# A change to a kernel

A Trainium2 kernel in Tile for eight cores. Each change is traced through the code before it is run; then its result is given, and at the end why.

## The inputs

From the reference program:

~~~python
kernel_name = 'mk_sandwich_d1_jaxref_r8_1efdc5'
~~~

The reference program's inputs, by name, type and shape, before any split over the cores:

~~~text
L0_attn_in_sequence_bwc: bfloat16 [2, 2048, 128]
L0_attn_projection_1nck: bfloat16 [1, 16, 128, 8]
L0_attn_halves: bfloat16 [16, 28]
L0_attn_diagonals_nk: bfloat16 [16, 8]
L0_attn_mixer_w: bfloat16 [128, 128]
L0_attn_mixer_b: bfloat16 [128]
L0_ffn_gate_w: bfloat16 [8, 128]
L0_ffn_beta: bfloat16 [8]
L0_ffn_gate_proj_w: bfloat16 [8, 128, 256]
L0_ffn_up_proj_w: bfloat16 [8, 128, 256]
L0_ffn_down_proj_w: bfloat16 [8, 256, 128]
L0_ffn_shared_gate_w: bfloat16 [1, 128, 256]
L0_ffn_shared_up_w: bfloat16 [1, 128, 256]
L0_ffn_shared_down_w: bfloat16 [1, 256, 128]
~~~

## The kernel

This version passes the check below.

~~~python
from contextlib import ExitStack
import ml_dtypes
import numpy as np
import concourse.bass as bass
from concourse import mybir
from concourse.libnrt import PhysicalAddress, get_dma_mask_from_physical
from concourse.replica_groups import logical_to_physical_core_id
A = mybir.AluOpType
F = mybir.ActivationFunctionType
X = mybir.AxisListType.X
bf = mybir.dt.bfloat16
f32 = mybir.dt.float32
E = mybir.EngineType
EPS = 1e-5
LAG = 16
KSEL = 2
CHUNKS = ((0,), (1,), (2,), (3,))
NC = len(CHUNKS)
TIE = 1e-6
def input_shard_spec():
    return {"L0_attn_in_sequence_bwc": ("core_a", ("core_b", "hbm"), None)}
def _consts():
    mask = np.kron(np.eye(16), np.ones((8, 8))).astype(np.float32)
    sym = np.zeros((8, 8, 36), np.float32)
    iu, ju = np.triu_indices(8, 1)
    for n, (i, j) in enumerate(zip(iu, ju)):
        sym[i, j, n] = 1
        sym[j, i, n] = 1
    for d in range(8):
        sym[d, d, 28 + d] = 1
    sym = np.tile(sym.reshape(8, 288), (16, 1))
    tie = np.tile(-TIE / 2 * np.arange(8, dtype=np.float32), (128, 1))
    s3 = np.zeros((128, 2), np.float32)
    s3[:, 1] = 1
    s3[1] = (1, -1)
    return np.concatenate([mask, sym, tie, s3], 1).astype(ml_dtypes.bfloat16)
def kernel(tc, ins, outs):
    nc = tc.nc
    x = ins["L0_attn_in_sequence_bwc"]
    out = outs[0]
    c1_d = nc.inline_tensor(_consts(), name="c1")
    V, S, P, T = nc.vector, nc.scalar, nc.gpsimd, nc.tensor
    mm = T.matmul
    with ExitStack() as es:
        sb = es.enter_context(tc.sbuf_pool(name="sb", bufs=1))
        wk = es.enter_context(tc.sbuf_pool(name="wk", bufs=2))
        fw = {
            n: es.enter_context(tc.sbuf_pool(name="f" + n, bufs=b)) for n, b in (("sg", 19), ("hh", 7), ("xet", 8))
        }
        psg = es.enter_context(tc.psum_pool(name="psg", bufs=2))
        psu = es.enter_context(tc.psum_pool(name="psu", bufs=2))
        psm = es.enter_context(tc.psum_pool(name="psm", bufs=2))
        psa = es.enter_context(tc.psum_pool(name="psa", bufs=1))
        es.enter_context(tc.manual_schedule(engines={E.PE, E.DVE, E.Activation, E.SP, E.Pool}))
        def pst(tag, shape, dt=f32):
            pool = {"pg": psg, "pu": psu, "pm": psm, "aa": psa, "ab": psa}[tag]
            return pool.tile(shape, dt, name=tag)
        def sbt(shape, dt, name):
            return sb.tile(shape, dt, name=name)
        def bc(ap, n):
            return ap.rearrange("p (t o) -> p t o", o=1).to_broadcast([128, ap.shape[1], n])
        xs = sbt([128, 4, 128], bf, "xs")
        nc.sync.dma_start(out=xs[:, 0:2], in_=x[0, 0:256].rearrange("(p t) c -> p t c", t=2))
        q = sbt([128, 16, 8], bf, "q")
        nc.sync.dma_start(out=q[:], in_=ins["L0_attn_projection_1nck"][0].rearrange("n c k -> c n k"))
        for i in range(2):
            nc.sync.dma_start(
                out=xs[64 * i : 64 * i + 64, 2:4],
                in_=x[0, 256:512].rearrange("(j a i) c -> i a j c", j=2, i=2)[i],
            )
        c1t = sbt([128, 426], bf, "c1t")
        nc.sync.dma_start(out=c1t[:], in_=c1_d[:, :])
        msk, sym, tie, s3 = c1t[:, 0:128], c1t[:, 128:416], c1t[:, 416:424], c1t[0:3, 424:426]
        hd = sbt([128, 36], bf, "hd")
        hv = ins["L0_attn_halves"][:, :].rearrange("n (o i) -> n o i", o=1).to_broadcast([16, 8, 28])
        dv = ins["L0_attn_diagonals_nk"][:, :].rearrange("n (o i) -> n o i", o=1).to_broadcast([16, 8, 8])
        nc.sync.dma_start(out=hd[:, 0:28], in_=hv)
        nc.sync.dma_start(out=hd[:, 28:36], in_=dv)
        gwt = sbt([128, 8], bf, "gwt")
        nc.sync.dma_start(out=gwt[:], in_=ins["L0_ffn_gate_w"][:, :].rearrange("e c -> c e"))
        wm = sbt([128, 128], bf, "wm")
        nc.sync.dma_start(out=wm[:], in_=ins["L0_attn_mixer_w"][:, :])
        bcol = sbt([128, 1], bf, "bcol")
        nc.sync.dma_start(out=bcol[:], in_=ins["L0_attn_mixer_b"][:].rearrange("(c o) -> c o", o=1))
        betat = sbt([128, 8], bf, "betat")
        nc.sync.dma_start(out=betat[:], in_=ins["L0_ffn_beta"][:].partition_broadcast(128))
        wg = sbt([128, 9, 256], bf, "wg")
        wu = sbt([128, 9, 256], bf, "wu")
        wd = sbt([128, 9, 2, 128], bf, "wd")
        nc.sync.dma_start(out=wg[:, 8], in_=ins["L0_ffn_shared_gate_w"][0])
        nc.sync.dma_start(out=wu[:, 8], in_=ins["L0_ffn_shared_up_w"][0])
        nc.sync.dma_start(out=wd[:, 8], in_=ins["L0_ffn_shared_down_w"][0].rearrange("(p j) h -> p j h", j=2))
        def load_experts(w, name, h):
            e = slice(h * 4, h * 4 + 4)
            pat = "e (p j) h -> p e j h" if w is wd else "e h m -> h e m"
            kw = {"j": 2} if w is wd else {}
            return nc.sync.dma_start(out=w[:, e], in_=ins[f"L0_ffn_{name}_proj_w"][e].rearrange(pat, **kw))
        warm = sbt([128, 128], bf, "warm")
        V.memset(warm[:], 0.5)
        idf = sbt([128, 128], f32, "idf")
        V.memset(idf[:], 0.0)
        P.affine_select(
            out=idf[:], in_=idf[:], compare_op=A.not_equal, fill=1.0, base=0,
            pattern=[[-1, 128]], channel_multiplier=1,
        )
        dum = sbt([128, 2], f32, "dum")
        V.memset(dum[:], 1.0)
        epst = sbt([128, 1], f32, "epst")
        V.memset(epst[:], EPS)
        nhalf = sbt([128, 4], f32, "nhalf")
        V.memset(nhalf[:], -0.5)
        S.activation(dum[:, 0:1], dum[:, 1:2], F.Sqrt)
        pid = nc.vector.partition_id()
        base = (pid // 4) * 4
        idt = sbt([128, 128], bf, "idt")
        V.tensor_copy(idt[:], idf[:])
        idb = idt[:]
        jg = sbt([128, 144], bf, "jg")
        V.tensor_scalar(jg[:, 0:128], idf[:], -1.0 / 128, None, A.add)
        jc = jg[:, 0:128]
        def keep_warm(tile, n):
            for _ in range(n):
                mm(tile, warm[:], warm[:], start=True, stop=True)
        dt0 = pst("ab", [128, 128])
        keep_warm(dt0[:], 18)
        cw = sbt([128, 4, 128], bf, "cw")
        P.memset(cw[:], 0.0)
        sall = sbt([128, 8, 8], f32, "sall")
        och = [sbt([128, len(ts), 128], bf, f"och{c}") for c, ts in enumerate(CHUNKS)]
        every = [sbt([(128, 64, 64)[i], 8, 2, 128], bf, f"ev{i}") for i in range(3)]
        cc = es.enter_context(
            tc.collective(
                replica_groups=[list(range(8))], shared_outs=[sall[:]] + [ev[:] for ev in every], sems=1 + NC
            )
        )
        xt = sbt([128, 4, 128], bf, "xt")
        st = sbt([128, 4, 6], f32, "st")
        mv = sbt([128, 4, 2], f32, "mv")
        for h in range(2):
            px = pst("pm", [128, 2, 128], bf)
            for i in range(2):
                T.transpose(px[:, i], xs[:, 2 * h + i], idb)
            if h == 0:
                S.copy(xt[:, 0:2], px[:])
                keep_warm(dt0[:], 5)
                qf = q[:].rearrange("c n k -> c (n k)")
                pq = pst("pu", [128, 128])
                mm(pq[:], jc, qf, start=True, stop=True)
                qhl = sbt([128, 2, 128], bf, "qhl")
                S.copy(qhl[:, 0], pq[:])
                pqt = pst("pu", [128, 128])
                mm(pqt[:], qf, jc, start=True, stop=True)
        S.copy(xt[:, 2:4], px[:])
        m1, v1 = mv[:, :, 0], mv[:, :, 1]
        v1e = sbt([128, 4], f32, "v1e")
        rr1 = sbt([128, 4], f32, "rr1")
        for h in range(2):
            ts = slice(2 * h, 2 * h + 2)
            V.bn_stats(st[:, 2 * h], xs[:, 2 * h])
            if h:
                V.tensor_tensor(qhl[:, 1], pq[:], qhl[:, 0], A.subtract)
            V.bn_stats(st[:, 2 * h + 1], xs[:, 2 * h + 1])
            for t in (2 * h, 2 * h + 1):
                V.bn_aggr(mv[:, t], st[:, t])
            V.tensor_scalar(v1e[:, ts], v1[:, ts], EPS, None, A.add)
            V.reciprocal(rr1[:, ts], v1e[:, ts])
        r1 = sbt([128, 4], f32, "r1")
        sd1 = sbt([128, 4], f32, "sd1")
        for ts in (slice(0, 2), slice(2, 4)):
            S.activation(r1[:, ts], rr1[:, ts], F.Sqrt)
        mp = sbt([128, 8, 36], bf, "mp")
        P.tensor_tensor(
            mp[:],
            sym.rearrange("p (j i) -> p j i", j=8),
            hd[:].rearrange("p (o i) -> p o i", o=1).to_broadcast([128, 8, 36]),
            A.mult,
        )
        pz = [pst("pg", [128, 2, 128]), pst("pg", [128, 1, 128]), pst("aa", [128, 1, 128])]
        zs = sbt([128, 4, 128], bf, "zs")
        for p, ts in zip((pz[:1], pz[1:]), ((0, 1), (2, 3))):
            for k in range(2):
                for t in ts:
                    mm(
                        p[(t - ts[0]) % len(p)][:, t if t < 2 else 0], xt[:, t], qhl[:, k],
                        start=(k == 0 and t != 1), stop=(k == 1 and t != 0),
                    )
        V.tensor_tensor(zs[:, 0:2], pz[0][:], bc(r1[:, 0:2], 128), A.mult)
        S.activation(zs[:, 2], pz[1][:, 0], F.Copy, scale=r1[:, 2:3])
        V.tensor_scalar(zs[:, 3], pz[2][:, 0], r1[:, 3:4], None, A.mult)
        S.activation(sd1[:], v1e[:], F.Sqrt)
        qct = sbt([128, 128], f32, "qct")
        S.copy(qct[:], pqt[:])
        sd3 = sbt([128, 4, 3], bf, "sd3")
        P.tensor_copy(sd3[:, :, 0], sd1[:])
        P.tensor_copy(sd3[:, :, 1], sd3[:, :, 0])
        P.tensor_tensor(sd3[:, :, 2], sd1[:], sd3[:, :, 0], A.subtract)
        keep_warm(dt0[:], 6)
        pt = pst("pm", [128, 128])
        for t in range(4):
            mm(pt[:], zs[:, t], zs[:, t], start=(t == 0), stop=(t == 3))
        keep_warm(dt0[:], 8)
        m8 = sbt([128, 8], f32, "m8")
        V.tensor_reduce(m8[:], mp[:], X, A.add)
        tm = sbt([128, 128], f32, "tm")
        V.tensor_tensor(tm[:], pt[:], msk, A.mult)
        sc = sbt([128, 8], f32, "sc")
        V.tensor_reduce(sc[:], tm[:].rearrange("p (n l) -> p l n", n=16), X, A.add)
        mbd = sbt([128, 16, 8], f32, "mbd")
        P.tensor_tensor(
            mbd[:],
            msk.rearrange("p (n l) -> p n l", n=16),
            m8[:].rearrange("p (o l) -> p o l", o=1).to_broadcast([128, 16, 8]),
            A.mult,
        )
        inc = cc.remote_dma_broadcast_einops(
            sall[:], sc[:], remote_sem=cc.sems[0], repeat="R p f -> S p R f"
        )
        cc.wait_inc(cc.sems[0], inc, acquire=[sall[:]])
        pgc = pst("pu", [128, 8])
        mm(pgc[:], jc, gwt[:], start=True, stop=True)
        S.activation(jg[:, 128:136], pgc[:], F.Copy, scale=0.5)
        V.scalar_tensor_tensor(jg[:, 136:144], pgc[:], 0.5, jg[:, 128:136], A.mult, A.subtract)
        psd = pst("aa", [3, 4, 128], bf)
        for t in range(4):
            T.transpose(psd[:, t], sd3[:, t], idb)
        sdt = sbt([3, 4, 128], bf, "sdt")
        S.copy(sdt[:], psd[:])
        e1 = sbt([128, 4], f32, "e1")
        P.tensor_scalar(e1[:], v1e[:], EPS, None, A.mult)
        bt = sbt([128, 8], f32, "bt")
        V.scalar_tensor_tensor(bt[:], betat[:], 0.5, tie, A.mult, A.add)
        pqm = pst("pu", [128, 128])
        mm(pqm[:], mbd[:].rearrange("p n l -> p (n l)"), qct[:], start=True, stop=True)
        keep_warm(dt0[:], 5)
        qmt = sbt([128, 128], f32, "qmt")
        S.copy(qmt[:], pqm[:])
        pw = pst("pu", [128, 136])
        mm(pw[:], wm[:], jg[:, 0:136], start=True, stop=False)
        mm(pw[:, 128:136], wm[:], jg[:, 136:144], start=False, stop=True)
        wma = sbt([128, 136], f32, "wma")
        S.copy(wma[:], pw[:])
        pb = pst("pu", [3, 136])
        s3f = sbt([3, 2], f32, "s3f")
        P.tensor_copy(s3f[:], s3)
        bh = sbt([3, 136], bf, "bh")
        b3c = bcol[:].to_broadcast([128, 3])
        mm(pb[:], b3c, jg[:, 0:136], start=True, stop=False)
        mm(pb[:, 128:136], b3c, jg[:, 136:144], start=False, stop=True)
        keep_warm(dt0[:], 3)
        S.copy(bh[:], pb[:])
        ssum = sbt([128, 8], f32, "ssum")
        ssum_i = V.tensor_reduce(ssum[:], sall[:, bass.ds(base, 4), :].rearrange("p r l -> p l r"), X, A.add)
        for h in range(2):
            for w, name in ((wg, "gate"), (wu, "up"), (wd, "down")):
                tc.add_manual_dep(
                    load_experts(w, name, h).ins,
                    ssum_i.ins.name,
                    mybir.DependencyInfo(mybir.DependencyClass.Sync, mybir.DependencyReason.DATA),
                    reason="exchange first",
                )
        sbd = sbt([128, 16, 8], f32, "sbd")
        V.tensor_tensor(
            sbd[:],
            msk.rearrange("p (n l) -> p n l", n=16),
            ssum[:].rearrange("p (o l) -> p o l", o=1).to_broadcast([128, 16, 8]),
            A.mult,
        )
        bs = sbt([3, 136], f32, "bs")
        V.tensor_scalar(bs[:], bh[:], s3f[:, 1:2], None, A.mult)
        b3 = sbt([3, 136], bf, "b3")
        V.scalar_tensor_tensor(b3[:], pb[:], s3f[:, 0:1], bs[:], A.mult, A.add)
        pv = pst("pm", [128, 136])
        mm(pv[:], sbd[:].rearrange("p n l -> p (n l)"), wma[:], start=True, stop=True)
        vv = sbt([128, 136], f32, "vv")
        S.copy(vv[:], pv[:])
        keep_warm(dt0[:], 6)
        pw2 = pst("pm", [128, 136])
        mm(pw2[:], qmt[:], vv[:], start=True, stop=True)
        pu_ = [pst(t, [128, 128]) for t in ("pg", "pu", "aa", "ab")]
        for t in range(4):
            mm(pu_[t][:], sdt[:, t], b3[:, 0:128], start=True, stop=False)
        dt2 = pst("pg", [128, 128])
        keep_warm(dt2[:], 3)
        w2 = sbt([128, 2, 136], bf, "w2")
        S.copy(w2[:, 0], pw2[:])
        V.tensor_tensor(w2[:, 1], pw2[:], w2[:, 0], A.subtract)
        pug = pst("pm", [128, 4, 8])
        for k in range(2):
            for t in range(4):
                mm(pu_[t][:], xt[:, t], w2[:, k, 0:128], start=False, stop=(k == 1))
        for t in range(4):
            for k in range(2):
                mm(pug[:, t], xt[:, t], w2[:, k, 128:136], start=(t == 0 and k == 0), stop=False)
        for t in range(4):
            mm(pug[:, t], sdt[:, t], b3[:, 128:136], start=False, stop=(t == 3))
        pxg = pst("pm", [128, 4, 8])
        for t in range(4):
            for k in range(2):
                mm(
                    pxg[:, t], xt[:, t], jg[:, 128 + 8 * k : 136 + 8 * k],
                    start=(t == 0 and k == 0), stop=(t == 3 and k == 1),
                )
        keep_warm(dt2[:], 20)
        ss = sbt([128, 4], f32, "ss")
        c2 = sbt([128, 4], f32, "c2")
        def square(t):
            ja = wk.tile([128, 128], f32, name="ja")
            S.activation(ja[:], pu_[t][:], F.Square, scale=128**-0.5, accum_out=ss[:, t : t + 1])
        def cov(t):
            jb = wk.tile([128, 128], f32, name="jb")
            V.scalar_tensor_tensor(
                jb[:], pu_[t][:], 1.0 / 64, xs[:, t], A.mult, A.mult, accum_out=c2[:, t : t + 1]
            )
        t4 = {n: sbt([128, 4], f32, n) for n in ("a4", "ra", "g1", "g2", "p4", "v3", "rv", "r2", "r3")}
        a4, ra, g1, g2, p4, v3, rv, r2, r3 = (t4[n] for n in ("a4", "ra", "g1", "g2", "p4", "v3", "rv", "r2", "r3"))
        xg, lg, lh, lr, lb, mx, sel, th = (
            sbt([128, 4, 8], f32, n) for n in ("xg", "lg", "lh", "lr", "lb", "mx", "sel", "th")
        )
        y1 = sbt([128, 4, 128], f32, "y1")
        x2 = sbt([128, 4, 128], bf, "x2")
        h, B = slice(0, 1), slice(1, 4)
        def make_y1(t):
            V.scalar_tensor_tensor(y1[:, t], pu_[t][:], r2[:, t : t + 1], xs[:, t], A.mult, A.add)
        def make_x2(eng, t):
            eng.tensor_scalar(x2[:, t], y1[:, t], m1[:, t : t + 1], r3[:, t : t + 1], A.subtract, A.mult)
        xb = [None] * NC
        def make_xt(c):
            pxt = pst("pg" if c == 0 else "pm", [128, 128], bf)
            T.transpose(pxt[:], x2[:, c], idb)
            if c == 0:
                keep_warm(dt2[:], 6)
            return pxt
        def make_xb(c, pxt=None):
            pxt = pxt or make_xt(c)
            xb[c] = sbt([128, 1, 128], bf, f"xb{c}")
            (V.tensor_copy if c < 1 else S.copy)(xb[c][:, 0], pxt[:])
        square(0)
        cov(2)
        V.tensor_tensor(a4[:, h], ss[:, h], e1[:, h], A.add)
        cov(3)
        V.reciprocal(ra[:, h], a4[:, h])
        square(1)
        square(2)
        S.activation(r2[:, h], ra[:, h], F.Sqrt)
        square(3)
        S.copy(xg[:], pxg[:])
        cov(0)
        V.scalar_tensor_tensor(g2[:, h], ss[:, h], ra[:, h], v1e[:, h], A.mult, A.add)
        cov(1)
        V.scalar_tensor_tensor(v3[:, h], c2[:, h], r2[:, h], g2[:, h], A.mult, A.add)
        V.tensor_tensor(a4[:, B], ss[:, B], e1[:, B], A.add)
        V.reciprocal(rv[:, h], v3[:, h])
        S.activation(r3[:, h], rv[:, h], F.Sqrt)
        V.reciprocal(ra[:, B], a4[:, B])
        S.activation(r2[:, B], ra[:, B], F.Sqrt)
        S.activation(dum[:, 0:1], dum[:, 1:2], F.Silu)
        P.tensor_tensor(g1[:, B], ss[:, B], ra[:, B], A.mult)
        P.tensor_tensor(g2[:, B], g1[:, B], v1e[:, B], A.add)
        make_y1(0)
        V.scalar_tensor_tensor(lg[:, 0], pug[:, 0], r2[:, h], xg[:, 0], A.mult, A.add)
        make_x2(V, 0)
        S.activation(th[:, 0], lg[:, 0], F.Tanh, scale=r3[:, h])
        V.tensor_tensor(p4[:, B], c2[:, B], r2[:, B], A.mult)
        V.scalar_tensor_tensor(lb[:, 0], lg[:, 0], r3[:, h], bt[:], A.mult, A.add)
        V.tensor_tensor(v3[:, B], p4[:, B], g2[:, B], A.add)
        for ts in (slice(1, 2), slice(2, 4)):
            P.tensor_tensor(r3[:, ts], v3[:, ts], nhalf[:, ts], A.pow)
        make_xb(0)
        V.max(mx[:, 0], lb[:, 0])
        V.tensor_tensor(lh[:, B], pug[:, B], bc(r2[:, B], 8), A.mult)
        V.tensor_scalar(sel[:, 0], lb[:, 0], mx[:, 0, 1:2], None, A.is_ge)
        make_y1(1)
        P.tensor_tensor(lg[:, B], lh[:, B], xg[:, B], A.add)
        P.tensor_tensor(lr[:, B], lg[:, B], bc(r3[:, B], 8), A.mult)
        P.tensor_tensor(
            lb[:, B], lr[:, B], bt[:].rearrange("p (o e) -> p o e", o=1).to_broadcast([128, 3, 8]), A.add
        )
        split = (((8,), (0, 1), (2, 3), (4, 5), (6, 7)), ((8, 0), (1, 2), (3, 4), (5, 6), (7,)))
        steps = [(c, es_) for c in range(NC) for es_ in split[c // 2]]
        steps[4], steps[5] = steps[5], steps[4]
        NS = len(steps)
        first = {c: min(n for n in range(NS) if steps[n][0] == c) for c in range(NC)}
        last = {c: max(n for n in range(NS) if steps[n][0] == c) for c in range(NC)}
        sgs, pus, xes, hhs = {}, {}, {}, {}
        acc = [None] * NC
        ct = sbt([128, 4, 128], bf, "ct")
        cbc = sbt([128, 8, 4, 128], bf, "cbc")
        def new(n, tile):
            c, es_ = steps[n]
            w = len(es_) * 2 * len(CHUNKS[c]) * 128
            return tile[:, 0:w].rearrange("p (k j t q) -> p k j t q", k=len(es_), j=2, t=len(CHUNKS[c]))
        def project(n, tag, w, rhs):
            pt_ = new(n, pst(tag, [128, 512]))
            for k, e in enumerate(steps[n][1]):
                for j in range(2):
                    mm(pt_[:, k, j], w[:, e, j::2], rhs[k], start=True, stop=True)
            return pt_
        def gate(n):
            c, es_ = steps[n]
            pg = project(n, "pg", wg, [xb[c][:]] * len(es_))
            sgs[n] = new(n, fw["sg"].tile([128, 512], bf, name="sg"))
            S.activation(sgs[n], pg, F.Silu)
        def up(n):
            pus[n] = project(n, "pm" if n > 8 and n % 3 == 0 else "pu", wu, xes[n])
        def hidden(n):
            hhs[n] = new(n, fw["hh"].tile([128, 512], bf, name="hh"))
            us = pus[n]
            if n == NS - 2:
                us = new(n, fw["hh"].tile([128, 512], bf, name="hh"))
                S.copy(us, pus[n])
                S.activation(dum[:, 0:1], dum[:, 1:2], F.Sqrt)
            V.tensor_tensor(hhs[n], sgs[n], us, A.mult)
        def by_pe(n):
            return 0 < n <= KSEL
        def scaled(n):
            c, es_ = steps[n]
            t0, nt = CHUNKS[c][0], len(CHUNKS[c])
            xes[n] = [xb[c][:]] * len(es_)
            routed = [e for e in es_ if e != 8]
            if not routed:
                return
            e0, ne = routed[0], len(routed)
            xet = fw["xet"].tile([128, ne, nt, 128], bf, name="xet")
            xin = xb[c][:].rearrange("p (o t) q -> p o t q", o=1).to_broadcast([128, ne, nt, 128])
            if by_pe(n) or n in (3, 5, 6, 7, 8):
                ps = pst("ab" if n == 2 else "pm", [128, ne, nt, 128])
                for k, e in enumerate(routed):
                    mm(
                        ps[:, k], idt[:, e : e + 1].to_broadcast([128, 128]), ct[:, t0 : t0 + nt],
                        start=True, stop=True,
                    )
            if by_pe(n):
                V.tensor_tensor(xet[:], ps[:], xin, A.mult)
            else:
                if n in (3, 5, 6, 7, 8):
                    S.copy(cbc[:, e0 : e0 + ne, t0 : t0 + nt], ps[:])
                P.tensor_tensor(xet[:], xin, cbc[:, e0 : e0 + ne, t0 : t0 + nt], A.mult)
            for k, e in enumerate(es_):
                if e != 8:
                    xes[n][k] = xet[:, e - e0]
        def spread(e, ts):
            nc.sync.dma_start(
                out=cbc[:, e, ts],
                in_=ct[e : e + 1, ts].rearrange("o (z t) q -> o z t q", z=1).to_broadcast(
                    [1, 128, ts.stop - ts.start, 128]
                ),
            )
        def down(n):
            c, es_ = steps[n]
            if n == first[c]:
                acc[c] = pst(("aa", "ab")[c % 2], [128, len(CHUNKS[c]), 128])
            for i in range(len(CHUNKS[c])):
                for k, e in enumerate(es_):
                    for j in range(2):
                        mm(
                            acc[c][:, i],
                            hhs[n][:, k, j, i],
                            wd[:, e, j],
                            start=(n == first[c] and i == 0 and k == 0 and j == 0),
                            stop=(n == last[c] and i == len(CHUNKS[c]) - 1 and k == len(es_) - 1 and j == 1),
                        )
        s4 = sbt([128, 4, 6], f32, "s4")
        v4 = sbt([128, 4, 2], f32, "v4")
        fc = sbt([128, 4, 128], f32, "fc")
        r4 = sbt([128, 4], f32, "r4")
        mr = sbt([128, 4], f32, "mr")
        ve = sbt([128, 4], f32, "ve")
        def norm(c, part):
            t = CHUNKS[c][0]
            col = slice(t, t + 1)
            if part == 0:
                V.bn_stats(s4[:, t], acc[c][:, 0])
            elif part == 1:
                V.bn_aggr(v4[:, t], s4[:, t])
            elif part == 2:
                V.tensor_scalar(ve[:, col], v4[:, t, 1:2], EPS, None, A.add)
            elif part == 3:
                P.tensor_tensor(r4[:, col], ve[:, col], nhalf[:, 0:1], A.pow)
            elif part == 4:
                S.activation(fc[:, t], acc[c][:, 0], F.Copy, scale=r4[:, col])
                S.activation(mr[:, col], v4[:, t, 0:1], F.Copy, scale=r4[:, col])
            elif c < 2:
                V.scalar_tensor_tensor(och[c][:, 0], fc[:, t], mr[:, col], y1[:, t], A.subtract, A.add)
            else:
                P.tensor_tensor(och[c][:, 0], fc[:, t], y1[:, t], A.add)
        out8 = out[:, :, :].rearrange("b (r n) h -> (b r) n h", r=4)
        def store(c):
            if c == 1:
                o = out8[:, 0:256].rearrange("r (p t) h -> p r t h", t=2)
            else:
                o = out8[:, 128 * c : 128 * c + 128].rearrange("r (a i) h -> a r i h", i=2)
            nc.sync.dma_start(out=o, in_=every[c - 1][:])
        def send(*cs):
            for arm in tc.SwitchCoreId([E.Pool, E.SP], n=128):
                r = arm.logical % 8
                phys = [
                    logical_to_physical_core_id(arm.logical - r + k, arm.node_id_4, trn_type="TRN2") for k in range(8)
                ]
                masks = [get_dma_mask_from_physical(p, phys[0]) for p in phys]
                home = PhysicalAddress.from_phys(phys[0], node_id=arm.node_id_4)
                total = sum(bin(m).count("1") for m in masks)
                for c in cs:
                    if c < 2:
                        pairs = [(every[0][:, r, c], och[c][:, 0])]
                    else:
                        pairs = [(every[c - 1][:, r, i], och[c][64 * i : 64 * i + 64, 0]) for i in range(2)]
                    for dst, src in pairs:
                        cc.remote_dma(
                            dst, src, remote_sem=cc.sems[1 + c],
                            pid=home.pnc, routing_id=home.rid, dma_engine_mask=masks[r],
                        )
                for c in cs:
                    if r == 0 and c > 0:
                        if c == 1:
                            cc.wait_inc(cc.sems[1], total, acquire=[every[0][:, :, 0]])
                        cc.wait_inc(
                            cc.sems[1 + c], total * (1 if c == 1 else 2),
                            acquire=[every[0][:, :, 1] if c == 1 else every[c - 1][:]],
                        )
                        store(c)
        def lead(n):
            return 5 if n < 6 else 4 if n < 10 else 3
        def downs(n):
            return range(n - 1, n) if 2 <= n < LAG else () if n == LAG else range(n - 2, n - 1) if n > LAG else ()
        def advance(n, xets):
            for k in range(xets + 1, min(n + 4 + (n >= last[1] + 2), NS - 1) + 1 if n >= 2 else 0):
                scaled(k)
                xets = k
            return xets
        scaled(0)
        gate(0)
        up(0)
        gate(1)
        V.scalar_tensor_tensor(cw[:, 0, 0:8], th[:, 0], 1.0, sel[:, 0], A.add, A.mult)
        make_x2(V, 1)
        pc = pst("pm", [128, 1, 128], bf)
        T.transpose(pc[:, 0], cw[:, 0], idb)
        V.tensor_scalar(ct[:, 0], pc[:, 0], 0.5, None, A.mult)
        make_y1(2)
        make_y1(3)
        gate(2)
        pxt = make_xt(1)
        make_xb(1, pxt)
        scaled(1)
        gate(3)
        for t in range(1, 4):
            V.max(mx[:, t], lb[:, t])
        hidden(0)
        V.tensor_tensor(sel[:, B], lb[:, B], mx[:, B, 1:2].to_broadcast([128, 3, 8]), A.is_ge)
        scaled(2)
        up(1)
        S.activation(th[:, B], lr[:, B], F.Tanh)
        V.scalar_tensor_tensor(cw[:, B, 0:8], th[:, B], 1.0, sel[:, B], A.add, A.mult)
        scaled(3)
        scaled(4)
        gate(4)
        scaled(5)
        gate(5)
        up(2)
        hidden(1)
        pc = pst("pm", [128, 3, 128], bf)
        for t in range(3):
            T.transpose(pc[:, t], cw[:, t + 1], idb)
        V.tensor_scalar(ct[:, B], pc[:], 0.5, None, A.mult)
        down(0)
        make_x2(P, 2)
        hidden(2)
        for e, t in ((6, 1), (7, 1), (0, 2), (1, 2), (2, 2), (3, 2), (4, 2), (5, 2)):
            spread(e, slice(t, 4))
        gates, xets = 5, 5
        for n in range(NS):
            if n == 9:
                make_xb(3)
            if n == 4:
                make_x2(P, 3)
            if n == last[0] + 3:
                norm(0, 2)
            if n > 4:
                xets = advance(n, xets)
            for c in range(3):
                if n == last[c] + 2:
                    norm(c, 0)
            if 2 <= n < NS - 1:
                up(n + 1)
                hidden(n + 1)
            if n <= 4:
                xets = advance(n, xets)
            if n == 4:
                make_xb(2)
            if n == last[0] + 2:
                norm(0, 1)
            if n == last[1] + 2:
                norm(1, 1)
                norm(1, 2)
                norm(1, 3)
            if n == last[1] + 4:
                norm(0, 5)
            if n == last[1] + 5:
                norm(1, 5)
                send(0, 1)
            if n == last[2] + 2:
                norm(2, 1)
                P.tensor_scalar(ve[:, 2:3], v4[:, 2, 1:2], EPS, None, A.add)
                norm(2, 3)
            if n == last[2] + 4:
                V.tensor_scalar(fc[:, 2], acc[2][:, 0], v4[:, 2, 0:1], r4[:, 2:3], A.subtract, A.mult)
                norm(2, 5)
            for k in downs(n):
                down(k)
            while gates < min(n + lead(n), NS - 1):
                gates += 1
                gate(gates)
            if n == last[0] + 3:
                norm(0, 3)
                norm(0, 4)
            if n == last[1] + 3:
                norm(1, 4)
        down(NS - 2)
        down(NS - 1)
        c = NC - 1
        norm(c, 0)
        norm(c, 1)
        S.activation(r4[:, 3:4], v4[:, 3, 1:2], F.Sqrt, bias=epst[:])
        V.tensor_scalar(fc[:, 3], acc[c][:, 0], v4[:, 3, 0:1], None, A.subtract)
        V.reciprocal(r4[:, 3:4], r4[:, 3:4])
        V.scalar_tensor_tensor(och[c][:, 0], fc[:, 3], r4[:, 3:4], y1[:, 3], A.mult, A.add)
        send(2, 3)
~~~

## The check

Each version is built for the chip and then run in the instruction-level simulator with its race detector on. The run must end, and the outputs must be finite and agree with the reference within bounds. A version can fail by a data race, a semaphore race, a deadlock, NaN or inf, wrong values, a read of memory that it has not written, or a refusal by the build. The simulator fills memory that was never written with NaN and refuses most reads of bytes that still belong to an earlier tile. Tile gives a tile its slot at its first write; tiles of one tag take their slots in the order in which the code first writes them, while other ready work may be reordered; a deadlock over slots is found when the kernel is built. The race detector takes semaphore waits and drains, with what follows from them, as order. Queue order serves between TensorE's matmuls and transposes, except in the row-tile case below; on another engine it does not order a compute instruction's write after an earlier compute instruction's read, whatever the distance. It also counts as data races, when nothing orders them, two engines on one PSUM bank and 32-partition quadrant, reads included; two matmuls from different row tiles of one tiling mode into one bank and quadrant; and two Pool instructions in which different Q7 cores both read or both write the same 16 partitions, the cores being counted from each operand's start partition. A wait on an engine's compute instruction covers its earlier compute instructions. Most reads of SBUF or PSUM bytes last written under another tensor's name are refused, padding included.

## Change 1, to the kernel above

~~~diff
--- before.py
+++ after.py
@@ -61,10 +61,10 @@
             return ap.rearrange("p (t o) -> p t o", o=1).to_broadcast([128, ap.shape[1], n])
         xs = sbt([128, 4, 128], bf, "xs")
         nc.sync.dma_start(out=xs[:, 0:2], in_=x[0, 0:256].rearrange("(p t) c -> p t c", t=2))
-        q = sbt([128, 16, 8], bf, "q")
-        nc.sync.dma_start(out=q[:], in_=ins["L0_attn_projection_1nck"][0].rearrange("n c k -> c n k"))
+        qn = sbt([16, 128, 8], bf, "qn")
+        nc.scalar.dma_start(out=qn[:], in_=ins["L0_attn_projection_1nck"][0])
         for i in range(2):
-            nc.sync.dma_start(
+            (nc.sync, nc.scalar)[i].dma_start(
                 out=xs[64 * i : 64 * i + 64, 2:4],
                 in_=x[0, 256:512].rearrange("(j a i) c -> i a j c", j=2, i=2)[i],
             )
@@ -134,32 +134,40 @@
             )
         )
         xt = sbt([128, 4, 128], bf, "xt")
+        q = sbt([128, 16, 8], bf, "q")
+        px = pst("pm", [128, 2, 128], bf)
+        for i in range(2):
+            T.transpose(px[:, i], xs[:, i], idb)
+        S.copy(xt[:, 0:2], px[:])
+        pqn = pst("pu", [128, 8, 16], bf)
+        for k in range(8):
+            T.transpose(pqn[:, k], qn[:, :, k], idt[0:16, 0:16])
         st = sbt([128, 4, 6], f32, "st")
         mv = sbt([128, 4, 2], f32, "mv")
-        for h in range(2):
-            px = pst("pm", [128, 2, 128], bf)
-            for i in range(2):
-                T.transpose(px[:, i], xs[:, 2 * h + i], idb)
-            if h == 0:
-                S.copy(xt[:, 0:2], px[:])
-                keep_warm(dt0[:], 5)
-                qf = q[:].rearrange("c n k -> c (n k)")
-                pq = pst("pu", [128, 128])
-                mm(pq[:], jc, qf, start=True, stop=True)
-                qhl = sbt([128, 2, 128], bf, "qhl")
-                S.copy(qhl[:, 0], pq[:])
-                pqt = pst("pu", [128, 128])
-                mm(pqt[:], qf, jc, start=True, stop=True)
+        for t in range(2):
+            V.bn_stats(st[:, t], xs[:, t])
+        V.tensor_copy(q[:], pqn[:].rearrange("c k n -> c n k"))
+        px = pst("pm", [128, 2, 128], bf)
+        for i in range(2):
+            T.transpose(px[:, i], xs[:, 2 + i], idb)
+        keep_warm(dt0[:], 2)
+        qf = q[:].rearrange("c n k -> c (n k)")
+        pq = pst("pu", [128, 128])
+        mm(pq[:], jc, qf, start=True, stop=True)
+        qhl = sbt([128, 2, 128], bf, "qhl")
+        pqt = pst("pu", [128, 128])
+        mm(pqt[:], qf, jc, start=True, stop=True)
         S.copy(xt[:, 2:4], px[:])
+        S.copy(qhl[:, 0], pq[:])
         m1, v1 = mv[:, :, 0], mv[:, :, 1]
         v1e = sbt([128, 4], f32, "v1e")
         rr1 = sbt([128, 4], f32, "rr1")
         for h in range(2):
             ts = slice(2 * h, 2 * h + 2)
-            V.bn_stats(st[:, 2 * h], xs[:, 2 * h])
             if h:
+                V.bn_stats(st[:, 2], xs[:, 2])
                 V.tensor_tensor(qhl[:, 1], pq[:], qhl[:, 0], A.subtract)
-            V.bn_stats(st[:, 2 * h + 1], xs[:, 2 * h + 1])
+                V.bn_stats(st[:, 3], xs[:, 3])
             for t in (2 * h, 2 * h + 1):
                 V.bn_aggr(mv[:, t], st[:, t])
             V.tensor_scalar(v1e[:, ts], v1[:, ts], EPS, None, A.add)
~~~

### Trace

1. The diff, hunk by hunk.
 - Loads: `q` by DMA is gone; new SBUF tile `qn` [16,128,8] bf16 is loaded by `nc.scalar.dma_start`. The i=1 half of `xs[:, 2:4]` also moves from the SP queue to the ACT queue.
 - Transposes: `q` [128,16,8] is now declared later. The first `px` (tag pm) keeps its two transposes and its copy. New `pqn` [128,8,16] bf16 (tag pu) takes eight transposes through `idt[0:16, 0:16]`.
 - `V.bn_stats` for t=0,1 moves up; `V.tensor_copy(q[:], ...)` is new; the second `px` (pm) comes next. `keep_warm(dt0[:], 2)` replaces 5.
 - `pq`, `pqt` (pu) and `qhl` keep their matmuls. `S.copy(qhl[:, 0], pq[:])` now follows `S.copy(xt[:, 2:4], px[:])`.
 - The statistics loop keeps `bn_stats` only for t=2 and t=3, under `if h`.

2. The load of `qn`. The source `ins["L0_attn_projection_1nck"][0]` is indexed n, c, k, since the old load rearranged "n c k -> c n k" into [128,16,8]. Hence n=16, c=128, k=8, which matches `qn`. Each partition receives one contiguous row of 1024 elements, 2048 bytes. Does the ACT queue allow it? It is a plain copy into the same bf16 type that the old HWDGE load used, and the Trainium skill's DMA page counts ACT beside SP as an HWDGE issuer. SBUF growth is 2 KiB per partition, against weights near 14 KiB, gather buffers near 12 KiB and working tiles of some tens of KiB, far below the limit.

3. The `xs` halves. For i=0 the SP queue writes partitions 0–63 and for i=1 the ACT queue writes 64–127, both in columns 2:4. Could two queues writing one tile race? The partition ranges are disjoint. The first readers are the transposes of `xs[:, 2]` and `xs[:, 3]` and the two `bn_stats`. Each reads all 128 partitions, so Tile's access history gives each a dependency on both DMAs. Both transfers sit on ACT ahead of `S.activation(dum...)` and depend on no earlier compute, so ACT is not held by them.

4. Shapes of the new transposes. For k=0 the input is `qn[:, :, 0]`: 16 partitions, 128 elements at a step of 8 elements. As a matmul this is a stationary [16,128] and a moving identity [16,16], K=16 on both, giving [128,16]. The output is `pqn[:, 0]`, [128,16] bf16. Both operands start at partition 0, and the identity's top-left corner is an identity. k=3 writes bytes 96–127 and k=7 writes bytes 224–255 of one 2 KiB bank. The existing `sd3` transposes have K=128 and M=3, so the orientation agrees: output partitions come from the input's free size.

5. Are two-byte transposes written where the pattern says? The Trainium skill's PSUM page warns that such a transpose fills aligned words two slots at a time, with odd counts or stepped outputs landing elsewhere. Here each output run is 16 elements at unit step, starting at 32·k bytes: an even count on a 4-byte boundary. Each element therefore lands at its own address. Clearing the bank's bits does no damage, because none of the eight accumulates and data is retained.

6. Is every byte that the copy reads written? Eight blocks of 16 cover all 128 elements of each partition of `pqn`. Its view "c k n -> c n k" gives [128,16,8], equal to `q`. VectorE reads bf16 from PSUM at element-aligned addresses, which is permitted, and writes SBUF. The value is q[c,n,k] = pqn[c,k,n] = qn[n,c,k], exactly what the old DMA delivered. The transpose goes bf16 to bf16 and is a pure move.

7. Slots of tag pu, two buffers. `pqn` takes one, `pq` the other, and `pqt` must wait for `pqn` to be released. Its only reader is `V.tensor_copy(q[:], ...)`. Can PE block VectorE here? PE order is first `px`, `pqn`, second `px`, two warmers, `pq`, `pqt`. VectorE order is bn_stats 0, bn_stats 1, copy to `q`, then `bn_aggr` work. The copy needs only the eight transposes, and `pq` itself already needs `q`. By `pqt` the slot is free, so no cycle exists.

8. The following pu tiles. `pgc` needs `pq` released: its readers are `S.copy(qhl[:, 0], pq[:])` and the subtraction for `qhl[:, 1]`, both emitted well before. `pqm` needs `pqt` released, after `S.copy(qct[:], pqt[:])`, also emitted earlier. The odd added tile only shifts which bank each later tile gets; releases come in the same sequence.

9. Tag pm. First writes still run `px`, `px`, `pt`. The first `px` is released by `S.copy(xt[:, 0:2], px[:])`, emitted before the name is rebound, and `S.copy(xt[:, 2:4], px[:])` follows the rebinding, so each copy reads its own tile. ACT order is now xt low, xt high, `qhl[:, 0]`. The xt high copy waits for second-half transposes that PE issues before `pq`, so no loop through ACT arises.

10. Bank conflicts. Could PE write a bank that another engine reads? While ACT reads `pq`, PE writes `pqt` in the other pu bank. While VectorE reads `pqn`, PE writes the second `px` in pm, warmers in ab, and `pq` only after the copy. ACT and VectorE both read `pq`, but the subtraction also reads `qhl[:, 0]`, which the ACT copy produces, so the two reads are ordered by that wait. PE overwriting the old `pqn` bank for `pqt` waits on the VectorE copy.

11. Row tiles. The K=16 transposes all use the row tile at partition 0, so no two different row tiles meet in `pqn`'s bank. The later full-row `pqt` write comes after a semaphore wait on VectorE.

12. Statistics. st[:,0] and st[:,1] are written before the loop and aggregated at h=0; at h=1, st[:,2], then the subtraction, then st[:,3], then the aggregation of 2 and 3. Each slot is written once before its read. `qhl[:, 1]` needs PE and ACT work that does not depend on any later VectorE instruction. Warmer counts touch only `dt0`, never read.

13. Weighing. No step left a fault. The riskiest new access is the eight strided K=16 transposes into `pqn` and its reuse by `pqt`. The even, aligned 16-element runs and `V.tensor_copy(q[:], ...)`, which `pq` must wait for, close it. The forecast is that the version passes.

Verdict before the run: it passes the check (chance of passing: 91 in 100).

### Result

The version passed the check.

## Why change 1 passed

A near version deadlocked:

~~~text
concourse.bass_interp.DeadlockException: Deadlock detected!
Tile pu_225 (needed by I-226, InstMatmult from kernel.py::156) is waiting for a slot of tag 'pu' (without tag= or offset=, a tile's tag is its name) of pool 'psu' (bufs=2); all of that tag's slots are held by pu_208, pu_222.
If the tiles on a line above must be live at the same time, raise bufs= for their tag or give some of them another tag.
Core 0, ins I-233, InstTensorCopy from kernel.py::169 deadlocked waiting for instruction I-226, InstMatmult from kernel.py::156 to complete in instruction I-233
[cut]
~~~

From that version to this one:

~~~diff
--- before.py
+++ after.py
@@ -135,6 +135,4 @@
         )
         xt = sbt([128, 4, 128], bf, "xt")
-        st = sbt([128, 4, 6], f32, "st")
-        mv = sbt([128, 4, 2], f32, "mv")
         q = sbt([128, 16, 8], bf, "q")
         px = pst("pm", [128, 2, 128], bf)
@@ -145,4 +143,9 @@
         for k in range(8):
             T.transpose(pqn[:, k], qn[:, :, k], idt[0:16, 0:16])
+        st = sbt([128, 4, 6], f32, "st")
+        mv = sbt([128, 4, 2], f32, "mv")
+        for t in range(2):
+            V.bn_stats(st[:, t], xs[:, t])
+        V.tensor_copy(q[:], pqn[:].rearrange("c k n -> c n k"))
         px = pst("pm", [128, 2, 128], bf)
         for i in range(2):
@@ -162,10 +165,8 @@
         for h in range(2):
             ts = slice(2 * h, 2 * h + 2)
-            V.bn_stats(st[:, 2 * h], xs[:, 2 * h])
             if h:
+                V.bn_stats(st[:, 2], xs[:, 2])
                 V.tensor_tensor(qhl[:, 1], pq[:], qhl[:, 0], A.subtract)
-            V.bn_stats(st[:, 2 * h + 1], xs[:, 2 * h + 1])
-            if not h:
-                V.tensor_copy(q[:], pqn[:].rearrange("c k n -> c n k"))
+                V.bn_stats(st[:, 3], xs[:, 3])
             for t in (2 * h, 2 * h + 1):
                 V.bn_aggr(mv[:, t], st[:, t])
~~~

The change could most easily have broken where `q` is filled. `V.tensor_copy(q[:], pqn[:].rearrange("c k n -> c n k"))` must stand before `mm(pq[:], jc, qf, ...)`. It is the only writer of `q` and the only reader of `pqn`.

In the passing version the copy is emitted ahead of both matmuls. It depends only on the eight transposes, the matmuls wait for it, and its end frees the slot of `pqn`. Tag `pu` has `bufs=2`, so `pqt` needs that slot while `pq` holds the other.

In the near version the copy stood inside the statistics loop, under `if not h`, after `pq` and `pqt`. Tile takes dependencies in code order, so the copy became a write that follows the matmuls' reads of `q`.

The message shows the cycle. I-233, the InstTensorCopy of line 169, is the copy to `q`; it waits for the matmul I-226 of line 156, which is the one into `pqt`. I-226 waits for a slot of `pu`, held by pu_208 and pu_222: `pqn` and `pq`, the only tiles of that tag written before `pqt`. The slot of `pqn` is freed only by that copy. Without the slot limit, `pq` would have read an unwritten `q` (not run).

The rule on slots comes from the message and the check; the dependency order follows from the code.

The trace in hindsight. The forecast was right. Step 7 decided it: it names the three `pu` tiles on two slots, notes that `pqt` must wait for `pqn`, and finds that the copy needs only the eight transposes while `pq` needs `q`. That order rules out the cycle of the near version. Step 13 names the same line.

The simulator's pass settles the doubts about the K=16 transposes into `pqn` and the ACT-queue loads within the check; it settles nothing about the chip.

To carry over. When a DMA load is replaced by transposes into a PSUM tile plus a copy, check that the copy is written before the first reader of its result, and that it frees its slot before a later tile of the same two-slot tag needs it.
